# Layer 1 feed-forward: re-timed Scalar-engine work (sum of squares, quantisation to levels) and a later context load

A Trainium2 kernel in raw Bass, reviewed for correctness before it was run.

## The reference

~~~python
import numpy as np
import jax
import jax.numpy as jnp
def _softmax(x, axis=-1):
    return jax.nn.softmax(x, axis=axis)
def _gelu(x):
    return jax.nn.gelu(x, approximate=True)
def _silu(x):
    return jax.nn.silu(x)
def _sigmoid(x):
    return jax.nn.sigmoid(x)
def _layernorm(x, axis=-1, eps=1e-05):
    m = jnp.mean(x, axis=axis, keepdims=True)
    v = jnp.var(x, axis=axis, keepdims=True)
    return (x - m) / jnp.sqrt(v + eps)
def _scatter_add(tgt, idx, src, axis=0):
    return tgt.at[idx].add(src)
def _segment_sum(src, seg, n):
    return jax.ops.segment_sum(src, seg, n)
kernel_name = 'mk_xattn_ffn_d2_seqx_r4_64bb9f'
def setup_inputs(seed: int=0):
    np.random.seed(seed)
    _w = jnp.asarray
    def _rec_inputs():
        import jax
        import jax.numpy as jnp
        _rk = jax.random.key(seed)
        x = 7.22e-05 + 1 * jax.random.normal(jax.random.fold_in(_rk, 1), (8, 256, 512), jnp.float32)
        _lenS = 256 - jax.random.randint(jax.random.fold_in(_rk, 7), (8,), 0, max(1, 256 // 4) + 1, jnp.int32)
        _lenS2 = 256 - jax.random.randint(jax.random.fold_in(_rk, 8), (8,), 0, max(1, 256 // 4) + 1, jnp.int32)
        _ctx_2048P = jax.random.normal(jax.random.fold_in(_rk, 11), (8, 16, 512), jnp.float32)
        _ctx_2048c = jax.random.dirichlet(jax.random.fold_in(_rk, 511), 0.3 * jnp.ones((16,), jnp.float32), (8, 256))
        _ctx_2048t = jnp.einsum('bsk,bkd->bsd', _ctx_2048c, _ctx_2048P)
        _ctx_2048t = _ctx_2048t * jax.lax.rsqrt(jnp.mean(jnp.square(_ctx_2048t)) + 1e-12) * 0.953939
        ctx_2048 = -0.000514642 + 1.00011 * (_ctx_2048t + 0.3 * jax.random.normal(jax.random.fold_in(_rk, 611), (8, 256, 512), jnp.float32))
        return (x, ctx_2048)
    x, ctx_2048 = _rec_inputs()
    def _L0_xattn_setup():
        import jax, jax.numpy as jnp
        import numpy as np
        HIDDEN = 512
        NUM_HEADS = 16
        NUM_KV_HEADS = 4
        HEAD_DIM = 128
        ROPE_THETA = 10000.0
        EPS = 1e-06
        def rms_norm(x, w, eps=EPS):
            var = jnp.mean(jnp.square(x), axis=-1, keepdims=True)
            return x * jax.lax.rsqrt(var + eps) * w
        def rope_cache(L, head_dim, theta, dtype):
            inv_freq = 1.0 / theta ** (jnp.arange(0, head_dim, 2, dtype=jnp.float32) / head_dim)
            t = jnp.arange(L, dtype=jnp.float32)
            freqs = jnp.outer(t, inv_freq)
            emb = jnp.concatenate([freqs, freqs], -1)
            cos = jnp.cos(emb).astype(dtype)[None, :, None, :]
            sin = jnp.sin(emb).astype(dtype)[None, :, None, :]
            return (cos, sin)
        def rotate_half(x):
            x1, x2 = jnp.split(x, 2, axis=-1)
            return jnp.concatenate([-x2, x1], axis=-1)
        key = jax.random.key(seed)
        ks = jax.random.split(key, 10)
        B, L, T = (2, 512, 128)
        q_out = NUM_HEADS * HEAD_DIM
        kv_out = NUM_KV_HEADS * HEAD_DIM
        s = lambda fan_in: 1.0 / np.sqrt(fan_in)
        return {'x': jax.random.normal(ks[0], (B, L, HIDDEN), jnp.float32), 'h_ctx_kv': jax.random.normal(ks[1], (B, T, HIDDEN), jnp.float32), 'wq': jax.random.normal(ks[2], (HIDDEN, q_out), jnp.float32) * s(HIDDEN), 'wk': jax.random.normal(ks[3], (HIDDEN, kv_out), jnp.float32) * s(HIDDEN), 'wv': jax.random.normal(ks[4], (HIDDEN, kv_out), jnp.float32) * s(HIDDEN), 'wo': jax.random.normal(ks[5], (q_out, HIDDEN), jnp.float32) * s(q_out), 'wk_ctx': jax.random.normal(ks[6], (HIDDEN, kv_out), jnp.float32) * s(HIDDEN), 'wv_ctx': jax.random.normal(ks[7], (HIDDEN, kv_out), jnp.float32) * s(HIDDEN), 'q_norm_w': jnp.ones((HEAD_DIM,), jnp.float32), 'k_norm_w': jnp.ones((HEAD_DIM,), jnp.float32)}
    _L0_xattn_all = _L0_xattn_setup()
    _L0_xattn_in = {k: v for k, v in _L0_xattn_all.items() if k in ('wq', 'wk', 'wv', 'wo', 'wk_ctx', 'wv_ctx', 'q_norm_w', 'k_norm_w')}
    del _L0_xattn_all
    def _L0_ffn_setup():
        import jax, jax.numpy as jnp
        import numpy as np
        EPS = 1e-05
        Q_MAX = 127.0
        def _quant_weight(w):
            gamma = jnp.mean(jnp.abs(w)) + EPS
            wq = jnp.clip(jnp.round(w / gamma), -1.0, 1.0) * gamma
            return w + jax.lax.stop_gradient(wq - w)
        def _quant_act(x):
            scale = Q_MAX / jnp.clip(jnp.max(jnp.abs(x), axis=-1, keepdims=True), EPS)
            xq = jnp.clip(jnp.round(x * scale), -Q_MAX - 1.0, Q_MAX) / scale
            return x + jax.lax.stop_gradient(xq - x)
        def bitlinear(x, w):
            return jnp.einsum('bsi,oi->bso', _quant_act(x), _quant_weight(w))
        key = jax.random.key(seed)
        k1, k2, k3 = jax.random.split(key, 3)
        B, S, d_model, d_ff = (4, 512, 512, 2048)
        x = jax.random.normal(k1, (B, S, d_model), dtype=jnp.float32)
        w1 = jax.random.normal(k2, (d_ff, d_model), dtype=jnp.float32) * 0.02
        w2 = jax.random.normal(k3, (d_model, d_ff), dtype=jnp.float32) * 0.02
        return {'x': x, 'w1': w1, 'w2': w2}
    _L0_ffn_all = _L0_ffn_setup()
    _L0_ffn_in = {k: v for k, v in _L0_ffn_all.items() if k in ('w1', 'w2')}
    del _L0_ffn_all
    def _L1_xattn_setup():
        import jax, jax.numpy as jnp
        import numpy as np
        key = jax.random.key(seed)
        k = jax.random.split(key, 6)
        B, S, D, NKV = (4, 1024, 512, 64)
        inv = D ** (-0.5)
        return {'x': jax.random.normal(k[0], (B, S, D), jnp.float32), 'W_qkv': jax.random.normal(k[1], (3 * D, D), jnp.float32) * inv, 'W_o': jax.random.normal(k[2], (D, D), jnp.float32) * inv, 'beta_q': jnp.array(1.0, jnp.float32), 'beta_k': jnp.array(1.0, jnp.float32), 'gate': jnp.array(0.0, jnp.float32), 'log_tau': jnp.array(0.0, jnp.float32), 'K_mem': jax.random.normal(k[3], (B, NKV, D), jnp.float32), 'V_mem': jax.random.normal(k[4], (B, NKV, D), jnp.float32), 'clip_k': 54}
    _L1_xattn_all = _L1_xattn_setup()
    _L1_xattn_in = {k: v for k, v in _L1_xattn_all.items() if k in ('W_qkv', 'W_o', 'beta_q', 'beta_k', 'gate', 'log_tau')}
    del _L1_xattn_all
    def _L1_ffn_setup():
        import jax, jax.numpy as jnp
        import numpy as np
        EPS = 1e-05
        RMS_EPS = 1e-06
        def activation_quant(x, num_bits=8):
            qn = -2 ** (num_bits - 1)
            qp = 2 ** (num_bits - 1) - 1
            xf = x.astype(jnp.float32)
            s = qp / jnp.clip(jnp.max(jnp.abs(xf), axis=-1, keepdims=True), EPS, None)
            return (jnp.clip(jnp.round(xf * s), qn, qp) / s).astype(x.dtype)
        def weight_quant(w):
            wf = w.astype(jnp.float32)
            s = 1.0 / jnp.clip(jnp.mean(jnp.abs(wf)), EPS, None)
            return (jnp.clip(jnp.round(wf * s), -1.0, 1.0) / s).astype(w.dtype)
        def bit_linear(x, w):
            qx = x + jax.lax.stop_gradient(activation_quant(x) - x)
            qw = w + jax.lax.stop_gradient(weight_quant(w) - w)
            return jnp.einsum('bsh,oh->bso', qx, qw)
        def rms_norm(x, weight, eps=RMS_EPS):
            xf = x.astype(jnp.float32)
            var = jnp.mean(xf * xf, axis=-1, keepdims=True)
            return weight * (xf * jax.lax.rsqrt(var + eps)).astype(x.dtype)
        key = jax.random.key(seed)
        k1, k2, k3, k4 = jax.random.split(key, 4)
        B, S, H, I = (2, 512, 512, 2048)
        scale = 1.0 / np.sqrt(H)
        return {'x': jax.random.normal(k1, (B, S, H), dtype=jnp.float32), 'w_gate': jax.random.normal(k2, (I, H), dtype=jnp.float32) * scale, 'w_up': jax.random.normal(k3, (I, H), dtype=jnp.float32) * scale, 'w_down': jax.random.normal(k4, (H, I), dtype=jnp.float32) * (1.0 / np.sqrt(I)), 'ln_weight': jnp.ones((I,), dtype=jnp.float32)}
    _L1_ffn_all = _L1_ffn_setup()
    _L1_ffn_in = {k: v for k, v in _L1_ffn_all.items() if k in ('w_gate', 'w_up', 'w_down', 'ln_weight')}
    del _L1_ffn_all
    return {'x': x, 'ctx_2048': ctx_2048, 'L0_xattn_wq': _L0_xattn_in['wq'], 'L0_xattn_wk': _L0_xattn_in['wk'], 'L0_xattn_wv': _L0_xattn_in['wv'], 'L0_xattn_wo': _L0_xattn_in['wo'], 'L0_xattn_wk_ctx': _L0_xattn_in['wk_ctx'], 'L0_xattn_wv_ctx': _L0_xattn_in['wv_ctx'], 'L0_xattn_q_norm_w': _L0_xattn_in['q_norm_w'], 'L0_xattn_k_norm_w': _L0_xattn_in['k_norm_w'], 'L0_ffn_w1': _L0_ffn_in['w1'], 'L0_ffn_w2': _L0_ffn_in['w2'], 'L1_xattn_W_qkv': _L1_xattn_in['W_qkv'], 'L1_xattn_W_o': _L1_xattn_in['W_o'], 'L1_xattn_beta_q': _L1_xattn_in['beta_q'], 'L1_xattn_beta_k': _L1_xattn_in['beta_k'], 'L1_xattn_gate': _L1_xattn_in['gate'], 'L1_xattn_log_tau': _L1_xattn_in['log_tau'], 'L1_ffn_w_gate': _L1_ffn_in['w_gate'], 'L1_ffn_w_up': _L1_ffn_in['w_up'], 'L1_ffn_w_down': _L1_ffn_in['w_down'], 'L1_ffn_ln_weight': _L1_ffn_in['ln_weight']}
def reference(x, ctx_2048, L0_xattn_wq, L0_xattn_wk, L0_xattn_wv, L0_xattn_wo, L0_xattn_wk_ctx, L0_xattn_wv_ctx, L0_xattn_q_norm_w, L0_xattn_k_norm_w, L0_ffn_w1, L0_ffn_w2, L1_xattn_W_qkv, L1_xattn_W_o, L1_xattn_beta_q, L1_xattn_beta_k, L1_xattn_gate, L1_xattn_log_tau, L1_ffn_w_gate, L1_ffn_w_up, L1_ffn_w_down, L1_ffn_ln_weight):
    import jax
    import jax.numpy as jnp
    def _L0_xattn_ref(x, h_ctx_kv, wq, wk, wv, wo, wk_ctx, wv_ctx, q_norm_w, k_norm_w):
        import jax, jax.numpy as jnp
        import numpy as np
        HIDDEN = 512
        NUM_HEADS = 16
        NUM_KV_HEADS = 4
        HEAD_DIM = 128
        ROPE_THETA = 10000.0
        EPS = 1e-06
        def rms_norm(x, w, eps=EPS):
            var = jnp.mean(jnp.square(x), axis=-1, keepdims=True)
            return x * jax.lax.rsqrt(var + eps) * w
        def rope_cache(L, head_dim, theta, dtype):
            inv_freq = 1.0 / theta ** (jnp.arange(0, head_dim, 2, dtype=jnp.float32) / head_dim)
            t = jnp.arange(L, dtype=jnp.float32)
            freqs = jnp.outer(t, inv_freq)
            emb = jnp.concatenate([freqs, freqs], -1)
            cos = jnp.cos(emb).astype(dtype)[None, :, None, :]
            sin = jnp.sin(emb).astype(dtype)[None, :, None, :]
            return (cos, sin)
        def rotate_half(x):
            x1, x2 = jnp.split(x, 2, axis=-1)
            return jnp.concatenate([-x2, x1], axis=-1)
        B, L, _ = x.shape
        T = h_ctx_kv.shape[1]
        rep = NUM_HEADS // NUM_KV_HEADS
        q = (x @ wq).reshape(B, L, NUM_HEADS, HEAD_DIM)
        k = (x @ wk).reshape(B, L, NUM_KV_HEADS, HEAD_DIM)
        v = (x @ wv).reshape(B, L, NUM_KV_HEADS, HEAD_DIM)
        q = rms_norm(q, q_norm_w)
        k = rms_norm(k, k_norm_w)
        k_ctx = (h_ctx_kv @ wk_ctx).reshape(B, T, NUM_KV_HEADS, HEAD_DIM)
        v_ctx = (h_ctx_kv @ wv_ctx).reshape(B, T, NUM_KV_HEADS, HEAD_DIM)
        k_ctx = rms_norm(k_ctx, k_norm_w)
        cos, sin = rope_cache(L, HEAD_DIM, ROPE_THETA, x.dtype)
        q = q * cos + rotate_half(q) * sin
        k = k * cos + rotate_half(k) * sin
        k_full = jnp.concatenate([k_ctx, k], axis=1)
        v_full = jnp.concatenate([v_ctx, v], axis=1)
        k_full = jnp.repeat(k_full, rep, axis=2)
        v_full = jnpp_repeat = jnp.repeat(v_full, rep, axis=2)
        i = jnp.arange(L)[:, None]
        j = jnp.arange(L)[None, :]
        causal = jnp.where(j > i, -jnp.inf, 0.0).astype(x.dtype)
        mask = jnp.concatenate([jnp.zeros((L, T), x.dtype), causal], axis=1)
        scale = 1.0 / np.sqrt(HEAD_DIM)
        scores = jnp.einsum('blhd,bmhd->bhlm', q, k_full) * scale + mask
        probs = jax.nn.softmax(scores, axis=-1)
        out = jnp.einsum('bhlm,bmhd->blhd', probs, v_full)
        out = out.reshape(B, L, NUM_HEADS * HEAD_DIM)
        return out @ wo
    def _L0_ffn_ref(x, w1, w2):
        import jax, jax.numpy as jnp
        import numpy as np
        EPS = 1e-05
        Q_MAX = 127.0
        def _quant_weight(w):
            gamma = jnp.mean(jnp.abs(w)) + EPS
            wq = jnp.clip(jnp.round(w / gamma), -1.0, 1.0) * gamma
            return w + jax.lax.stop_gradient(wq - w)
        def _quant_act(x):
            scale = Q_MAX / jnp.clip(jnp.max(jnp.abs(x), axis=-1, keepdims=True), EPS)
            xq = jnp.clip(jnp.round(x * scale), -Q_MAX - 1.0, Q_MAX) / scale
            return x + jax.lax.stop_gradient(xq - x)
        def bitlinear(x, w):
            return jnp.einsum('bsi,oi->bso', _quant_act(x), _quant_weight(w))
        h = bitlinear(x, w1)
        h = jnp.square(jax.nn.relu(h))
        return bitlinear(h, w2)
    def _L1_xattn_ref(x, W_qkv, W_o, beta_q, beta_k, gate, log_tau, K_mem, V_mem, clip_k):
        import jax, jax.numpy as jnp
        import numpy as np
        D = x.shape[-1]
        scale = D ** (-0.5)
        qkv = x @ W_qkv.T
        Q = qkv[..., :D]
        alpha = jax.nn.sigmoid(gate)
        tau = jnp.exp(log_tau)
        coef = (alpha * beta_q + (1.0 - alpha) * beta_k) * scale * tau
        scores = coef * jnp.einsum('bsd,bnd->bsn', Q, K_mem)
        scores = scores - jnp.max(scores, axis=-1, keepdims=True)
        thr = jax.lax.top_k(scores, clip_k)[0][..., -1:]
        scores = jnp.where(scores < thr, -jnp.inf, scores)
        att = jax.nn.softmax(scores, axis=-1)
        out = jnp.einsum('bsn,bnd->bsd', att, V_mem)
        return out @ W_o.T
    def _L1_ffn_ref(x, w_gate, w_up, w_down, ln_weight):
        import jax, jax.numpy as jnp
        import numpy as np
        EPS = 1e-05
        RMS_EPS = 1e-06
        def activation_quant(x, num_bits=8):
            qn = -2 ** (num_bits - 1)
            qp = 2 ** (num_bits - 1) - 1
            xf = x.astype(jnp.float32)
            s = qp / jnp.clip(jnp.max(jnp.abs(xf), axis=-1, keepdims=True), EPS, None)
            return (jnp.clip(jnp.round(xf * s), qn, qp) / s).astype(x.dtype)
        def weight_quant(w):
            wf = w.astype(jnp.float32)
            s = 1.0 / jnp.clip(jnp.mean(jnp.abs(wf)), EPS, None)
            return (jnp.clip(jnp.round(wf * s), -1.0, 1.0) / s).astype(w.dtype)
        def bit_linear(x, w):
            qx = x + jax.lax.stop_gradient(activation_quant(x) - x)
            qw = w + jax.lax.stop_gradient(weight_quant(w) - w)
            return jnp.einsum('bsh,oh->bso', qx, qw)
        def rms_norm(x, weight, eps=RMS_EPS):
            xf = x.astype(jnp.float32)
            var = jnp.mean(xf * xf, axis=-1, keepdims=True)
            return weight * (xf * jax.lax.rsqrt(var + eps)).astype(x.dtype)
        h = jax.nn.silu(bit_linear(x, w_gate)) * bit_linear(x, w_up)
        h = rms_norm(h, ln_weight)
        return bit_linear(h, w_down)
    x = x + _L0_xattn_ref(_layernorm(x, axis=-1), ctx_2048, L0_xattn_wq, L0_xattn_wk, L0_xattn_wv, L0_xattn_wo, L0_xattn_wk_ctx, L0_xattn_wv_ctx, L0_xattn_q_norm_w, L0_xattn_k_norm_w)
    x = x + _L0_ffn_ref(_layernorm(x, axis=-1), L0_ffn_w1, L0_ffn_w2)
    x = x + _L1_xattn_ref(_layernorm(x, axis=-1), L1_xattn_W_qkv, L1_xattn_W_o, L1_xattn_beta_q, L1_xattn_beta_k, L1_xattn_gate, L1_xattn_log_tau, ctx_2048, ctx_2048, 54)
    x = x + _L1_ffn_ref(_layernorm(x, axis=-1), L1_ffn_w_gate, L1_ffn_w_up, L1_ffn_w_down, L1_ffn_ln_weight)
    return x
_drawn_inputs = setup_inputs
def setup_inputs(seed=0):
    import zlib
    import numpy as np
    out = dict(_drawn_inputs(seed))
    spreads = {'L0_xattn_q_norm_w': (1.0, 0.2),
     'L0_xattn_k_norm_w': (1.0, 0.2),
     'L1_ffn_ln_weight': (1.0, 0.2)}
    factors = {}
    for name, (base, spread) in spreads.items():
        noise = np.random.default_rng([zlib.crc32(name.encode()), seed]).standard_normal(out[name].shape)
        drawn = base * np.exp(spread * noise) if base else spread * noise
        out[name] = jnp.asarray(drawn.astype(out[name].dtype))
    for name, factor in factors.items():
        out[name] = (out[name] * factor).astype(out[name].dtype)
    return out
~~~

## The kernel before

This version passed the check below.

Parts that the change does not touch are left out, as marked.

~~~python
from contextlib import ExitStack
import numpy as np
import concourse.bass as bass
from concourse import mybir
F32 = mybir.dt.float32
F32R = mybir.dt.float32r
BF16 = mybir.dt.bfloat16
F16 = mybir.dt.float16
ALU = mybir.AluOpType
ACT = mybir.ActivationFunctionType
AX = mybir.AxisListType.X
NB = 8
NT = 16
D = 512
DH = 128
FF = 2048
SCALE = float(1.0 / np.sqrt(128))
TOPK = 54
MAGIC = 1536.0
MASK = -float(2.0 ** 126)
class Lane:
    def __init__(self, eng, name, sem):
# ... lines 23 to 27 left out
    def wait(self, *tokens):
        for t in tokens:
            if t is not None and self.seen.get(t[0], 0) < t[2]:
                self.seen[t[0]] = t[2]
                self.e.wait_ge(t[1], t[2])
# ... lines 33 to 45 left out
def block_kernel(nc, a, out):
    with ExitStack() as top:
        sem = lambda n: top.enter_context(nc.semaphore(n))
        V = Lane(nc.vector, "v", sem("s_v"))
        A = Lane(nc.scalar, "a", sem("s_a"))
        G = Lane(nc.gpsimd, "g", sem("s_g"))
        P = Lane(nc.tensor, "p", sem("s_p"))
        S = Lane(nc.sync, "s", sem("s_s"))
        slot = lambda n: Slot(n, sem("d_" + n))
        ot_dram = nc.dram_tensor("ot_scratch", (NT, 4, 128, 2, 512), F32, kind="Internal").ap()
        x2_dram = nc.dram_tensor("x2_scratch", (NT, 128, D), F32, kind="Internal").ap()
        def sb(stack, name, shape, dt):
            return stack.enter_context(nc.sbuf_tensor(name, shape, dt))
        banks = [top.enter_context(nc.psum_tensor(f"bank{i}", [128, 512], F32)) for i in range(4)]
        quad = top.enter_context(nc.psum_tensor("quad", [128, 4, 512], F32))
# ... lines 61 to 76 left out
        def split(raw, hi, lo, ready, hi_on):
            if hi_on == "a":
                A.wait(*ready)
                t = A.sig(nc.scalar.copy(hi, raw))
            else:
                V.wait(*ready)
                t = V.sig(nc.vector.tensor_copy(hi, raw))
# ... lines 84 to 88 left out
        def attention():
# ... lines 90 to 115 left out
            d_raw = [slot(f"raw{j}") for j in range(3)]
            free = [None] * 3
            n = 0
            for g in range(4):
                for src, dst, w in (("wkc", wkc, 1024), ("wkv", wkv, 1024), ("wq", wq, 2048)):
# ... lines 121 to 123 left out
                    r = raw[:, k, 0:w].rearrange("p (k n) -> p k n", k=4)
                    _, free[k] = split(r, dst[0][:, g, :, :], dst[1][:, g, :, :], [t], "a" if n % 2 else "v")
                    n += 1
            t_w = free[(n - 1) % 3]
# ... lines 128 to 136 left out
            PT = [sb(st, f"PT{j}", [128, 2, 512], F32R) for j in range(2)]
            OT = [sb(st, f"OT{j}", [128, 512], F32R) for j in range(2)]
# ... lines 139 to 143 left out
            ev = {}
            tb = {"free": None}
            st6 = small[:, 0:12]
            mv = small[:, 12:16]
# ... lines 148 to 160 left out
            def load(j):
# ... lines 162 to 164 left out
                S.wait(ev.get(("stg free", j - 2)))
                src = a["ctxT"][2 * b + k] if k < 2 else a["x"][2 * b + k - 2]
                ev["stg", j] = d_stg[j % 2].go(S, stg[:, j % 2, :], src)
            def ctx_tile(b, t):
# ... lines 169 to 172 left out
                A.wait(*ready)
                th = A.sig(nc.scalar.copy(hi, raw))
                G.wait(th, *ready)
                u = G.sig(nc.gpsimd.tensor_tensor(lo, raw, hi.bitcast(F32), ALU.subtract))
                ev["stg free", j] = ev["cT", b, t] = u
                load(j + 2)
            def ln_a(b, t):
# ... lines 180 to 183 left out
                V.wait(V.sig(nc.vector.bn_aggr(mv[:, 2 * t:2 * t + 2], st6[:, 6 * t:6 * t + 6])))
                G.wait(V.sig(nc.vector.tensor_scalar(ve[:, t:t + 1], mv[:, 2 * t + 1:2 * t + 2], 1e-5, None, ALU.add)))
                ev["ln rs", j] = rstd_of(ve[:, t:t + 1], rs[:, t:t + 1])
            def ln_b(b, t):
# ... lines 188 to 206 left out
            def kv_proj(bg, self_):
                b, g = divmod(bg, 4)
                src = xT if self_ else cT
                w = wkv if self_ else wkc
                P.wait(*([ev["xT", b, 0], ev["xT", b, 1]] if self_ else [ev["cT", b, 0], ev["cT", b, 1]]))
                P.wait(ev.get("bK free"))
                for t in range(2):
# ... lines 214 to 223 left out
                A.wait(tp, ev.get("sq free"))
                ta = A.sig(nc.scalar.activation(s2, kv[:, 0], ACT.Square))
                V.wait(ta)
                tr = V.sig(nc.vector.tensor_reduce(kss[:, 0:2], s2, AX, ALU.add))
# ... lines 228 to 249 left out
            def v_split(bg, self_):
                kv = bK[:].rearrange("p (t c n) -> p c t n", t=2, c=2)
                kt0 = 2 if self_ else 0
                vh = vv[0][:, bg % 2, kt0:kt0 + 2, :]
                vl = vv[1][:, bg % 2, kt0:kt0 + 2, :]
                prior = ev["pv done", 2 * bg - 3] if bg > 1 else None
                _, u = split(kv[:, 1], vh, vl, [ev["kv mm", bg, int(self_)], ev["kT psum"], prior], "a")
                ev["bK free"] = ev["v", bg, int(self_)] = u
            def k_turn(bg, self_):
                off = 256 if self_ else 0
                P.wait(ev["kn", bg, int(self_)])
                for t in range(2):
# ... lines 262 to 268 left out
                if self_:
                    _, u = split(kp, kh, kl, [tp, prior], "a")
                else:
                    A.wait(tp, prior)
                    t = A.sig(nc.scalar.activation(kh, kp, ACT.Copy, scale=kwcol[:]))
# ... lines 274 to 277 left out
            def q_proj(i):
# ... lines 279 to 288 left out
                A.wait(tp, ev.get("sq free"))
                ta = A.sig(nc.scalar.activation(sq[:], bQ[:], ACT.Square))
                V.wait(ta, ev.get("t1 free"), ev.get("t2 free"))
                q = bQ[:].rearrange("p (h n) -> p h n", h=4)
# ... lines 293 to 309 left out
            def q_turn(i):
# ... lines 311 to 318 left out
                V.wait(ev["qrs", i], ev.get(("exp", i - 2, 3)))
                ev["cq", i] = V.sig(nc.vector.tensor_scalar(cq[:, i % 2, :], qrs, SCALE, None, ALU.mult))
            def s_unit(i, h):
                bg, qt = divmod(i, 2)
# ... lines 323 to 335 left out
                tn = V.sig(nc.vector.tensor_tensor(nb[:, i % 2, h:h + 1], nm[:, i % 2, h:h + 1], cq[:, i % 2, h:h + 1],
                                                   ALU.mult))
                A.wait(tn, ev.get(("t mm", i - 2, 3 if qt else 2)), ev.get(("ri", i - 2, h)))
                ev["exp", i, h] = A.sig(nc.scalar.activation(Pt[i % 2][:, h, 0:n], bank[:, 0:n], ACT.Exp,
                                                             bias=nb[:, i % 2, h:h + 1], scale=cq[:, i % 2, h:h + 1],
                                                             accum_out=sm[:, i % 2, h:h + 1]))
            def s_norm(i, h):
                n = 384 + 128 * (i % 2)
# ... lines 344 to 379 left out
            def o_out(i):
                if i < 0:
                    return
                th, tl = split(bO[:], OT[0][:], OT[1][:], [ev["pv done", i], ev.get("ot")], "a")
                ev["bO free"] = tl
                b, g, qt = i // 8, i // 2 % 4, i % 2
                S.wait(th, tl)
                d_ot.go(S, ot_dram[2 * b + qt, g, :, 0, :], OT[0][:].bitcast(F32))
                ev["ot"] = d_ot.go(S, ot_dram[2 * b + qt, g, :, 1, :], OT[1][:].bitcast(F32))
            NBLK = 8 * NB
# ... lines 390 to 466 left out
        def ternary(name, raw, out3, gam, ready, clip):
            acc = gam[:, 4:8]
            A.wait(*ready)
            for c in range(4):
                t = A.sig(nc.scalar.activation(out3[:, c * 2048:c * 2048 + 2048], raw[:, c * 2048:c * 2048 + 2048],
                                               ACT.Abs, accum_out=acc[:, c:c + 1]))
            P.wait(t, *ready)
            t = P.sig(nc.tensor.matmul(banks[3][:, 0:4], ones[:], acc, start=True, stop=True))
            V.wait(t, *ready)
            V.wait(V.sig(nc.vector.tensor_reduce(gam[:, 3:4], banks[3][:, 0:4], AX, ALU.add)))
            op = ALU.max if clip else ALU.add
            V.wait(V.sig(nc.vector.tensor_scalar(gam[:, 0:1], gam[:, 3:4], 1.0 / (512 * 2048), 1e-5, ALU.mult, op)))
            V.sig(nc.vector.tensor_scalar(gam[:, 1:2], gam[:, 0:1], 0.5, None, ALU.mult))
            V.wait(V.sig(nc.vector.tensor_scalar(gam[:, 2:3], gam[:, 0:1], -0.5, None, ALU.mult)))
            for c in range(4):
                s = slice(c * 2048, c * 2048 + 2048)
                V.wait(V.sig(nc.vector.tensor_scalar(out3[:, s], raw[:, s], gam[:, 2:3], None, ALU.is_lt)))
                t = V.sig(nc.vector.scalar_tensor_tensor(out3[:, s], raw[:, s], gam[:, 1:2], out3[:, s],
                                                         ALU.is_gt, ALU.subtract))
            return t
        def quantise(x, amax, col, xh, ready):
            V.wait(*ready)
            V.wait(V.sig(nc.vector.tensor_scalar(col[:, 0:1], amax, 1e-5, None, ALU.max)))
            V.wait(V.sig(nc.vector.reciprocal(col[:, 1:2], col[:, 0:1])))
            V.wait(V.sig(nc.vector.tensor_scalar(col[:, 2:3], col[:, 1:2], 127.0, None, ALU.mult)))
            return V.sig(nc.vector.tensor_scalar(xh, x, col[:, 2:3], MAGIC, ALU.mult, ALU.add))
        def ffn0(start):
            st = ExitStack()
# ... lines 495 to 534 left out
            ev = {}
            tt = {0: None, 1: None}
            def loads(n):
                if n >= NT:
# ... lines 539 to 557 left out
            def norm(n):
# ... lines 559 to 564 left out
                V.wait(V.sig(nc.vector.bn_aggr(c[:, 6:8], c[:, 0:6])))
                G.wait(V.sig(nc.vector.tensor_scalar(c[:, 8:9], c[:, 7:8], 1e-5, None, ALU.add)))
                V.wait(rstd_of(c[:, 8:9], c[:, 9:10]))
                V.wait(V.sig(nc.vector.tensor_scalar(xn[:], x, c[:, 6:7], c[:, 9:10], ALU.subtract, ALU.mult)))
# ... lines 569 to 580 left out
            def up(n):
# ... lines 582 to 598 left out
                V.wait(V.sig(nc.vector.tensor_tensor(c[:, 18:19], c[:, 17:18], c[:, 17:18], ALU.mult)))
                V.wait(V.sig(nc.vector.tensor_scalar(c[:, 19:20], c[:, 18:19], 1e-5, None, ALU.max)))
                V.wait(V.sig(nc.vector.reciprocal(c[:, 20:21], c[:, 19:20])))
                V.wait(V.sig(nc.vector.tensor_scalar(c[:, 21:22], c[:, 20:21], 127.0, c[:, 16:17], ALU.mult, ALU.mult)))
# ... lines 603 to 607 left out
                ev["g", n] = t
                V.wait(t, ev.get(("ht", n - 1)))
                ev["hh", n] = V.sig(nc.vector.tensor_scalar(hh[:], vq[:], MAGIC, None, ALU.add))
            def h_turn(n):
                P.wait(ev["hh", n])
                for j in range(2):
# ... lines 614 to 620 left out
                    tt[j] = A.sig(nc.scalar.activation(hT[:, j * 1024:j * 1024 + 1024], bank, ACT.Copy, bias=-MAGIC))
                ev["ht", n] = t
                ev["hT", n] = tt[1]
            def down(n):
# ... lines 625 to 655 left out
        def layer1(start):
# ... lines 657 to 671 left out
            d_r = [slot("l_r0"), slot("l_r1")]
            free = [None, None]
            for n, (src, dst) in enumerate((("wg", wg), ("wu", wu), ("wd", wd))):
                k = n % 2
# ... lines 676 to 691 left out
            V.wait(t)
            V.wait(V.sig(nc.vector.tensor_scalar(co[:, 6:7], co[:, 4:5], 1.0, None, ALU.add)))
            V.wait(V.sig(nc.vector.reciprocal(co[:, 7:8], co[:, 6:7])))
            V.sig(nc.vector.tensor_scalar(co[:, 8:9], co[:, 7:8], -1.0, 1.0, ALU.mult, ALU.add))
# ... lines 696 to 718 left out
            h = sb(st, "bh", [128, 2048], F32)
            hw = sb(st, "bhw", [128, 2048], F32)
            junk = sb(st, "junk", [128, 512], BF16)
            hh = sb(st, "bhh", [128, 2048], F16)
            hT = sb(st, "bhT", [128, 2048], BF16)
# ... lines 724 to 733 left out
            ev = {}
            fr = {"bT": None, "A0": None, "A1": None, "bM": None}
            queues = {}
            rank = {}
# ... lines 738 to 741 left out
            def pull(key):
                cost = next(queues[key], None)
                if cost is None:
                    del queues[key]
                    return 100
                return cost
            def fill(budget, but=None):
                while budget > 0:
                    two = sorted((k for k in queues if k != but), key=lambda k: (rank[k], k[1]))[:2]
                    if not two:
                        return
                    turns[0] += 1
                    budget -= pull(two[turns[0] % len(two)])
            def finish(key):
                while key in queues:
                    pull(key)
                    if key in queues:
                        fill(1, key)
            def col(n):
                return cl[:, n // 2 % 5, n % 2, :]
            def row(n):
                return xs[:, n // 2 % 5, n % 2, :]
            def loads(b):
                if b >= NB:
                    return
                for t in range(2):
                    n = 2 * b + t
                    S.wait(ev.get(("out", n - 10)))
                    ev["x", n] = d_x[n % 10].go(S, row(n), x2_dram[n])
            def ctx(b, c):
                if b < 0 or b >= NB:
                    return
                src, dst = (("ctxT", kT), ("ctx", vv))[c]
                for t in range(2):
                    S.wait(ev.get(("cn free", c, t)))
                    tl = d_c[2 * c + t].go(S, cn[:, c, t, :], a[src][2 * b + t])
                    if c == 0:
                        r = cn[:, 0, t, :].rearrange("p (k n) -> p k n", k=4)
                        d0, d1 = (dst[j][:, :, t * 128:t * 128 + 128] for j in range(2))
                        prior = ev.get(("s mm", 2 * b - 1))
                    else:
                        r = cn[:, 1, t, :]
                        d0, d1 = (dst[j][:, t, :] for j in range(2))
                        prior = ev.get(("o mm", b - 1))
                    A.wait(tl, prior)
                    th = A.sig(nc.scalar.copy(d0, r))
                    G.wait(tl, th)
                    u = G.sig(nc.gpsimd.tensor_tensor(d1, r, d0.bitcast(F32), ALU.subtract))
                    ev["cn free", c, t] = ev["ctx", b, c] = u
            def stats(x, ready, c):
                V.wait(*ready)
# ... lines 793 to 797 left out
                V.wait(t)
                G.wait(V.sig(nc.vector.tensor_scalar(c[:, 8:9], c[:, 7:8], 1e-5, None, ALU.add)))
                t = rstd_of(c[:, 8:9], c[:, 9:10])
                yield 80
                V.wait(t)
            def xa(n):
                c = col(n)
                x = row(n)
                yield from stats(x, [ev["x", n]], c)
# ... lines 807 to 841 left out
            def xc(n):
                b, t = divmod(n, 2)
                P.wait(ev["qT", b], ev["ctx", b, 0], fr[f"A{t}"])
                i = 0
                for p, q in ((0, 0), (1, 0), (0, 1)):
# ... lines 847 to 854 left out
            def topk(n):
                t = n % 2
                c = col(n)
                s = sc[:, t, :]
                w = wk[:, t, :]
# ... lines 860 to 862 left out
                V.wait(tm)
                tn = V.sig(nc.vector.tensor_scalar(c[:, 32:33], c[:, 16:17], -1.0, None, ALU.mult))
                A.wait(ev["sc", n], tn, ev.get(("p turn", n // 2 - 1)))
                ev["exp", n] = A.sig(nc.scalar.activation(pm[:, t, :], s, ACT.Exp, bias=c[:, 32:33]))
                yield 80
# ... lines 868 to 877 left out
                k = 24 + (TOPK - 49)
                tm = V.sig(nc.vector.tensor_scalar(c[:, 33:34], c[:, k:k + 1], c[:, 16:17], None, ALU.subtract))
                yield 80
                V.wait(tm)
# ... lines 882 to 884 left out
                tm = V.sig(nc.vector.scalar_tensor_tensor(pm[:, t, :], w, 1.0, pm[:, t, :], ALU.mult, ALU.mult,
                                                          accum_out=c[:, 34:35]))
                yield 340
                V.wait(tm)
# ... lines 889 to 892 left out
                                                            ALU.mult, ALU.mult))
            def xd(b):
                P.wait(ev["pm", 2 * b], ev["pm", 2 * b + 1], fr["bT"])
                for k in range(2):
                    for t in range(2):
                        o = k * 256 + t * 128
                        m = nc.tensor.transpose(bT[:, o:o + 128], pm[:, t, k * 128:k * 128 + 128], idf[:])
                tp = P.sig(m)
                ev["p turn", b] = tp
                _, u = split(bT[:].rearrange("p (k n) -> p k n", k=2), pT[0][:], pT[1][:],
                             [tp, ev.get(("o mm", b - 1))], "a")
                fr["bT"] = ev["pT", b] = u
            def xe(b):
                P.wait(ev["pT", b], ev["ctx", b, 1])
                for j in range(2):
                    P.wait(fr[f"A{j}"])
                    for mm in range(2):
                        m0 = (2 * j + mm) * 128
                        n = 0
                        for p, q in ((0, 0), (1, 0), (0, 1)):
                            for k in range(2):
                                m = nc.tensor.matmul(bA[j][:, mm * 256:mm * 256 + 256], vv[p][:, k, m0:m0 + 128],
                                                     pT[q][:, k, :], start=(n == 0), stop=(n == 5))
                                n += 1
                    tp = P.sig(m)
                    d = [oT[i][:, 2 * j:2 * j + 2, :] for i in range(2)]
                    _, u = split(bA[j][:].rearrange("p (m n) -> p m n", m=2), d[0], d[1],
                                 [tp, ev.get(("y mm", 2 * b - 1))], "a")
                    fr[f"A{j}"] = ev["oT", b] = u
                    fill(300)
                ev["o mm", b] = tp
            def xf(n):
                b, t = divmod(n, 2)
                P.wait(ev["oT", b], fr[f"A{t}"])
                i = 0
                for p, q in ((0, 0), (1, 0), (0, 1)):
                    for k in range(4):
                        m = nc.tensor.matmul(bA[t][:], oT[p][:, k, t * 128:t * 128 + 128], wo[q][:, k, :],
                                             start=(i == 0), stop=(i == 11))
                        i += 1
                tp = P.sig(m)
                ev["y mm", n] = tp
                V.wait(tp)
                fr[f"A{t}"] = ev["x3", n] = V.sig(nc.vector.tensor_tensor(row(n), bA[t][:], row(n), ALU.add))
            def fa(n):
                c = col(n)
                x = row(n)
                yield from stats(x, [ev["x3", n]], c)
                t = V.sig(nc.vector.tensor_scalar(fn[:], x, c[:, 6:7], c[:, 9:10], ALU.subtract, ALU.mult))
                yield 460
                V.wait(t)
                t = V.sig(nc.vector.tensor_reduce(c[:, 10:11], fn[:], AX, ALU.max, apply_absolute_value=True))
                yield 600
                V.wait(t)
                t = V.sig(nc.vector.tensor_scalar(c[:, 11:12], c[:, 10:11], 1e-5, None, ALU.max))
                yield 80
                V.wait(t)
                t = V.sig(nc.vector.reciprocal(c[:, 12:13], c[:, 11:12]))
                V.sig(nc.vector.tensor_scalar(c[:, 36:37], c[:, 11:12], 1.0 / 127, gam[:, 0, 0:1], ALU.mult, ALU.mult))
                ev["cg", n] = V.sig(nc.vector.tensor_scalar(c[:, 37:38], c[:, 11:12], 1.0 / 127, gam[:, 1, 0:1],
                                                            ALU.mult, ALU.mult))
                V.wait(t)
                t = V.sig(nc.vector.tensor_scalar(c[:, 13:14], c[:, 12:13], 127.0, None, ALU.mult))
                yield 80
                V.wait(t, ev.get(("xt", n - 1)))
                ev["xh", n] = V.sig(nc.vector.tensor_scalar(xh[:], fn[:], c[:, 13:14], MAGIC, ALU.mult, ALU.add))
            def fa_turn(n):
                P.wait(ev["xh", n], fr["bT"])
                bank = bT[:].bitcast(F16)
                for k in range(4):
                    m = nc.tensor.transpose(bank[:, k * 128:k * 128 + 128], xh[:, k * 128:k * 128 + 128], idh[:])
                tp = P.sig(m)
                ev["xt", n] = tp
                A.wait(tp, ev.get(("g mm", n - 1)))
                fr["bT"] = ev["xq", n] = A.sig(nc.scalar.activation(xq[:], bank[:, 0:512], ACT.Copy, bias=-MAGIC))
            def fb(n, hook, count):
                c = col(n)
                P.wait(ev["xq", n])
                for j in range(4):
                    if j in hook:
                        hook[j]()
                    u = 2 * (j % 2)
                    s = slice(j * 512, j * 512 + 512)
                    P.wait(ev.get(("gu", u)))
                    for w, o in ((wg, 0), (wu, 1)):
                        for k in range(4):
                            m = nc.tensor.matmul(quad[:, u + o, :], xq[:, k * 128:k * 128 + 128],
                                                 w[:, k * 2048 + j * 512:k * 2048 + j * 512 + 512],
                                                 start=(k == 0), stop=(k == 3))
                        tp = P.sig(m)
                        if o == 0:
                            A.wait(tp, ev["cg", n], ev.get(("gu", u)))
                            ta = A.sig(nc.scalar.activation(sg[:, j % 2, :], quad[:, u, :], ACT.Silu,
                                                            scale=c[:, 36:37]))
                    V.wait(tp, ta, ev.get(("ssq", n - 1, j)), ev.get(("hw", n - 1, j)))
                    th = ev["gu", u] = V.sig(nc.vector.scalar_tensor_tensor(h[:, s], quad[:, u + 1, :], c[:, 37:38],
                                                                            sg[:, j % 2, :], ALU.mult, ALU.mult))
                    G.wait(th, ev.get(("hh", n - 1)))
                    ev["hw", n, j] = G.sig(nc.gpsimd.tensor_tensor(hw[:, s], h[:, s], lnw[:, s], ALU.mult))
                    A.wait(th)
                    ev["ssq", n, j] = A.sig(nc.scalar.activation(junk[:], h[:, s], ACT.Square,
                                                                 accum_out=c[:, 44 + j:45 + j]))
                    fill(count)
                    if j:
                        hmax(n, j - 1)
                ev["g mm", n] = tp
            def hmax(n, j):
                c = col(n)
                V.wait(ev["hw", n, j])
                ev["hmax", n] = V.sig(nc.vector.tensor_reduce(c[:, 40 + j:41 + j], hw[:, j * 512:j * 512 + 512], AX,
                                                              ALU.max, apply_absolute_value=True))
            def fc(n):
                c = col(n)
                V.wait(ev["ssq", n, 3])
                t = V.sig(nc.vector.tensor_reduce(c[:, 48:49], c[:, 44:48], AX, ALU.add))
                yield 80
                V.wait(t)
                t = V.sig(nc.vector.tensor_scalar(c[:, 49:50], c[:, 48:49], 1.0 / 2048, 1e-6, ALU.mult, ALU.add))
                G.wait(t)
                tr = rstd_of(c[:, 49:50], c[:, 50:51])
                yield 80
                hmax(n, 3)
                yield 600
                V.wait(ev["hmax", n])
                t = V.sig(nc.vector.tensor_reduce(c[:, 51:52], c[:, 40:44], AX, ALU.max))
                yield 80
                V.wait(t, tr)
                t = V.sig(nc.vector.tensor_scalar(c[:, 52:53], c[:, 51:52], c[:, 50:51], 1e-5, ALU.mult, ALU.max))
                yield 80
                V.wait(t)
                t = V.sig(nc.vector.reciprocal(c[:, 53:54], c[:, 52:53]))
                V.sig(nc.vector.tensor_scalar(c[:, 55:56], c[:, 52:53], 1.0 / 127, gam[:, 2, 0:1], ALU.mult, ALU.mult))
                yield 80
                V.wait(t)
                t = V.sig(nc.vector.tensor_scalar(c[:, 54:55], c[:, 53:54], 127.0, c[:, 50:51], ALU.mult, ALU.mult))
                A.wait(t, ev["hw", n, 3], ev.get(("ht", n - 1, 1)))
                for j in range(2):
                    s = slice(j * 1024, j * 1024 + 1024)
                    ev["hh", n, j] = ev["hh", n] = A.sig(nc.scalar.activation(hh[:, s], hw[:, s], ACT.Copy,
                                                                              bias=MAGIC, scale=c[:, 54:55]))
            def turn(n, j):
                which = ("bT", "bM")[j]
                P.wait(ev["hh", n, j], fr[which])
                bank = (bT, bM)[j][:].bitcast(F16)
                for k in range(8):
                    m = nc.tensor.transpose(bank[:, k * 128:k * 128 + 128],
                                            hh[:, (8 * j + k) * 128:(8 * j + k) * 128 + 128], idh[:])
                tp = ev["ht", n, j] = P.sig(m)
                A.wait(tp, ev.get(("down", n - 1)))
                fr[which] = ev["hT", n, j] = A.sig(nc.scalar.activation(hT[:, j * 1024:j * 1024 + 1024], bank,
                                                                       ACT.Copy, bias=-MAGIC))
            def down(n):
                c = col(n)
                P.wait(ev["hT", n, 0], ev["hT", n, 1], fr["bM"])
                for k in range(16):
                    m = nc.tensor.matmul(bM[:], hT[:, k * 128:k * 128 + 128], wd[:, k * 512:k * 512 + 512],
                                         start=(k == 0), stop=(k == 15))
                ev["down", n] = P.sig(m)
                V.wait(ev["down", n])
                x = row(n)
                fr["bM"] = V.sig(nc.vector.scalar_tensor_tensor(x, bM[:], c[:, 55:56], x, ALU.mult, ALU.add))
                S.wait(fr["bM"])
                ev["out", n] = d_o[n % 10].go(S, out[n], x)
            loads(0)
            loads(1)
            ctx(0, 0)
            for t in range(2):
                start_q(("xa", t), xa(t), 0)
            for t in range(2):
                finish(("xa", t))
                xa_turn(t)
            for s in range(NB + 3):
                x_, o_, f_ = s < NB, 1 <= s <= NB, 2 <= s <= NB + 1
                o = s - 1
                n = 2 * (s - 2)
                m1 = n - 1
                g_ = 0 <= m1 < NT
                if f_:
                    start_q(("fa", n + 1), fa(n + 1), 3)
                    fb(n, {2: lambda: turn(m1, 0), 3: lambda: turn(m1, 1)} if g_ else {}, 700)
                elif g_:
                    turn(m1, 0)
                    turn(m1, 1)
                if g_:
                    down(m1)
                loads(s + 2)
                if f_:
                    start_q(("fc", n), fc(n), 2)
                fill(2700)
                if s + 1 < NB:
                    for t in range(2):
                        start_q(("xa", 2 * s + 2 + t), xa(2 * s + 2 + t), 4)
                def between():
                    if o_:
                        finish(("tk", 2 * o))
                        finish(("tk", 2 * o + 1))
                        xd(o)
                if x_:
                    xb(s, between)
                else:
                    between()
                if o_:
                    xe(o)
                if f_:
                    finish(("fc", n))
                ctx(s, 1)
                if x_:
                    xc(2 * s)
                    fill(1200)
                    xc(2 * s + 1)
                    start_q(("tk", 2 * s), topk(2 * s), 5)
                    start_q(("tk", 2 * s + 1), topk(2 * s + 1), 5)
                if f_:
                    finish(("fa", n + 1))
                    fa_turn(n + 1)
                if s + 1 < NB:
                    finish(("xa", 2 * s + 2))
                    xa_turn(2 * s + 2)
                if o_:
                    xf(2 * o)
                    start_q(("fa", 2 * o), fa(2 * o), 0)
                fill(1900)
                if s + 1 < NB:
                    finish(("xa", 2 * s + 3))
                    xa_turn(2 * s + 3)
                if o_:
                    xf(2 * o + 1)
                fill(1900)
                for t in range(2):
                    rank["tk", 2 * s + t] = 1
                if f_:
                    fb(n + 1, {1: lambda: turn(n, 0), 2: lambda: turn(n, 1)}, 700)
                    start_q(("fc", n + 1), fc(n + 1), 0)
                ctx(s + 1, 0)
                if o_:
                    finish(("fa", 2 * o))
                    fa_turn(2 * o)
                if f_:
                    fill(1500)
                    down(n)
                    finish(("fc", n + 1))
            assert not queues
            S.wait(*[ev["out", n] for n in range(NT)])
            st.close()
        t = attention()
        ones = sb(top, "ones", [128, 128], F32)
        V.wait(*t)
        P.wait(V.sig(nc.vector.memset(ones[:], 1.0)))
        t = ffn0(t)
        layer1(t)
def kernel(**inputs):
    import concourse.bacc as _bacc
    from concourse.bass_utils import run_bass_kernel_spmd as _run
    f = {k: np.asarray(v) for k, v in inputs.items()}
    c = np.ascontiguousarray
    x = f["x"].reshape(NT, 128, D)
    ctx = f["ctx_2048"].reshape(NT, 128, D)
    inv = (1.0 / np.float32(10000.0) ** (np.arange(0, 128, 2, dtype=np.float32) / np.float32(128))).astype(np.float32)
    fr = np.outer(np.arange(256, dtype=np.float32), inv).astype(np.float32)
    cos = np.cos(fr).astype(np.float32)
    sin = np.sin(fr).astype(np.float32)
    cosf = np.concatenate([cos, cos], 1).reshape(2, 128, 128)
    sinf = np.concatenate([-sin, sin], 1).reshape(2, 128, 128)
    qw, kw = f["L0_xattn_q_norm_w"], f["L0_xattn_k_norm_w"]
    row = lambda w: np.broadcast_to(w[None], (128, 128))
    swap = lambda w: np.concatenate([w[64:], w[:64]])
    rope = np.stack([cosf[0], cosf[1], sinf[0], sinf[1], row(qw), row(swap(qw)), row(kw), row(swap(kw))], 1)
    kmaj = lambda w, k: w.reshape(k, 128, -1).transpose(1, 0, 2)
    grp = lambda w, n: w.reshape(4, 128, 4, n).transpose(2, 1, 0, 3)
    pair = lambda p, q: np.concatenate([grp(p, 128), grp(q, 128)], 3).reshape(4, 128, 1024)
    tri = np.where(np.arange(128)[None] > np.arange(128)[:, None], np.float32(MASK), np.float32(0))
    arrays = {
        "x": x,
        "ctx": ctx,
        "ctxT": ctx.reshape(NT, 128, 4, 128).transpose(0, 3, 2, 1).reshape(NT, 128, 512),
        "ident": np.eye(128, dtype=np.float32),
        "mask": tri.astype(np.float32),
        "kw_col": kw.reshape(128, 1),
        "rope": rope,
        "wq": grp(f["L0_xattn_wq"], 512).reshape(4, 128, 2048),
        "wkv": pair(f["L0_xattn_wk"], f["L0_xattn_wv"]),
        "wkc": pair(f["L0_xattn_wk_ctx"], f["L0_xattn_wv_ctx"]),
        "wo": f["L0_xattn_wo"].reshape(4, 4, 128, 512).transpose(0, 2, 1, 3).reshape(4, 128, 2048),
        "w1": kmaj(f["L0_ffn_w1"].T, 4).reshape(128, 8192),
        "w2": kmaj(f["L0_ffn_w2"].T, 16).reshape(128, 8192),
        "wg": kmaj(f["L1_ffn_w_gate"].T, 4).reshape(128, 8192),
        "wu": kmaj(f["L1_ffn_w_up"].T, 4).reshape(128, 8192),
        "wd": kmaj(f["L1_ffn_w_down"].T, 16).reshape(128, 8192),
        "aq": kmaj(f["L1_xattn_W_qkv"][:512].T, 4).reshape(128, 2048),
        "ao": kmaj(f["L1_xattn_W_o"].T, 4).reshape(128, 2048),
        "lnw": np.broadcast_to(f["L1_ffn_ln_weight"][None], (128, 2048)),
        "scal": np.broadcast_to(np.stack([f["L1_xattn_beta_q"], f["L1_xattn_beta_k"], f["L1_xattn_gate"],
                                          f["L1_xattn_log_tau"]]).reshape(1, 4), (128, 4)),
    }
    arrays = {f"in_{k}": c(v) for k, v in arrays.items()}
    nc = _bacc.Bacc("TRN2", target_bir_lowering=False, num_devices=1)
    aps = {k[3:]: nc.dram_tensor(k, v.shape, mybir.dt.from_np(v.dtype), kind="ExternalInput").ap()
           for k, v in arrays.items()}
    out = nc.dram_tensor("out_0", (NT, 128, D), F32, kind="ExternalOutput").ap()
    block_kernel(nc, aps, out)
    r = _run(nc, [arrays], core_ids=[0])
    return r.results[0]["out_0"].reshape(8, 256, 512)
~~~

## The change

The change shortens the Scalar engine's stalls in the second feed-forward block. Each sum-of-squares activation but a tile's last is held back until the next slice's Silu has been issued, so it no longer waits for the Vector product at once. The two activations that turn `hw` into integer levels leave the `fc` generator and become `levels(n)`, issued either behind the first Silu of the following tile or at a fixed point in the step. The key load `ctx(s + 1, 0)` moves behind `fa_turn(2 * o)`, so the transposed activations reach `xq` sooner.

~~~diff
--- before.py
+++ after.py
@@ -964,9 +964,9 @@
                 tp = P.sig(m)
                 ev["xt", n] = tp
                 A.wait(tp, ev.get(("g mm", n - 1)))
                 fr["bT"] = ev["xq", n] = A.sig(nc.scalar.activation(xq[:], bank[:, 0:512], ACT.Copy, bias=-MAGIC))
-            def fb(n, hook, count):
+            def fb(n, hook, count, first=None):
                 c = col(n)
                 P.wait(ev["xq", n])
                 for j in range(4):
                     if j in hook:
@@ -983,20 +983,26 @@
                         if o == 0:
                             A.wait(tp, ev["cg", n], ev.get(("gu", u)))
                             ta = A.sig(nc.scalar.activation(sg[:, j % 2, :], quad[:, u, :], ACT.Silu,
                                                             scale=c[:, 36:37]))
+                            if j:
+                                square(n, j - 1)
+                            elif first:
+                                first()
                     V.wait(tp, ta, ev.get(("ssq", n - 1, j)), ev.get(("hw", n - 1, j)))
                     th = ev["gu", u] = V.sig(nc.vector.scalar_tensor_tensor(h[:, s], quad[:, u + 1, :], c[:, 37:38],
                                                                             sg[:, j % 2, :], ALU.mult, ALU.mult))
                     G.wait(th, ev.get(("hh", n - 1)))
                     ev["hw", n, j] = G.sig(nc.gpsimd.tensor_tensor(hw[:, s], h[:, s], lnw[:, s], ALU.mult))
-                    A.wait(th)
-                    ev["ssq", n, j] = A.sig(nc.scalar.activation(junk[:], h[:, s], ACT.Square,
-                                                                 accum_out=c[:, 44 + j:45 + j]))
                     fill(count)
                     if j:
                         hmax(n, j - 1)
+                square(n, 3)
                 ev["g mm", n] = tp
+            def square(n, j):
+                A.wait(ev["gu", 2 * (j % 2)], ev.get("junk"))
+                ev["junk"] = ev["ssq", n, j] = A.sig(nc.scalar.activation(junk[:], h[:, j * 512:j * 512 + 512], ACT.Square,
+                                                             accum_out=col(n)[:, 44 + j:45 + j]))
             def hmax(n, j):
                 c = col(n)
                 V.wait(ev["hw", n, j])
                 ev["hmax", n] = V.sig(nc.vector.tensor_reduce(c[:, 40 + j:41 + j], hw[:, j * 512:j * 512 + 512], AX,
@@ -1024,9 +1030,12 @@
                 V.sig(nc.vector.tensor_scalar(c[:, 55:56], c[:, 52:53], 1.0 / 127, gam[:, 2, 0:1], ALU.mult, ALU.mult))
                 yield 80
                 V.wait(t)
                 t = V.sig(nc.vector.tensor_scalar(c[:, 54:55], c[:, 53:54], 127.0, c[:, 50:51], ALU.mult, ALU.mult))
-                A.wait(t, ev["hw", n, 3], ev.get(("ht", n - 1, 1)))
+                ev["quant", n] = t
+            def levels(n):
+                c = col(n)
+                A.wait(ev["quant", n], ev["hw", n, 3], ev.get(("ht", n - 1, 1)))
                 for j in range(2):
                     s = slice(j * 1024, j * 1024 + 1024)
                     ev["hh", n, j] = ev["hh", n] = A.sig(nc.scalar.activation(hh[:, s], hw[:, s], ACT.Copy,
                                                                               bias=MAGIC, scale=c[:, 54:55]))
@@ -1068,10 +1077,12 @@
                 m1 = n - 1
                 g_ = 0 <= m1 < NT
                 if f_:
                     start_q(("fa", n + 1), fa(n + 1), 3)
-                    fb(n, {2: lambda: turn(m1, 0), 3: lambda: turn(m1, 1)} if g_ else {}, 700)
+                    fb(n, {2: lambda: turn(m1, 0), 3: lambda: turn(m1, 1)} if g_ else {}, 700,
+                       (lambda: levels(m1)) if g_ else None)
                 elif g_:
+                    levels(m1)
                     turn(m1, 0)
                     turn(m1, 1)
                 if g_:
                     down(m1)
@@ -1094,8 +1105,9 @@
                 if o_:
                     xe(o)
                 if f_:
                     finish(("fc", n))
+                    levels(n)
                 ctx(s, 1)
                 if x_:
                     xc(2 * s)
                     fill(1200)
@@ -1122,12 +1134,12 @@
                     rank["tk", 2 * s + t] = 1
                 if f_:
                     fb(n + 1, {1: lambda: turn(n, 0), 2: lambda: turn(n, 1)}, 700)
                     start_q(("fc", n + 1), fc(n + 1), 0)
-                ctx(s + 1, 0)
                 if o_:
                     finish(("fa", 2 * o))
                     fa_turn(2 * o)
+                ctx(s + 1, 0)
                 if f_:
                     fill(1500)
                     down(n)
                     finish(("fc", n + 1))
~~~

## The check

The check is the build for the chip, then a run in the instruction-level simulator with its race detector on. The run must end, and the outputs must be finite and agree with the reference within bounds. The ways it can end:

A. it passes
B. a data race: two accesses to the same memory (SBUF, PSUM or DRAM) that nothing orders, a PSUM bank conflict among them
C. a semaphore race: a wait that different increments can meet, or an increment or clear that is not ordered with a wait and can change what the wait sees
D. deadlock or hang: instructions wait on each other for ever, whether the build finds the cycle, the simulator stops, or the run times out
E. NaN or inf turns up in an output or on the way
F. wrong values: finite, but they differ from the reference by more than the check allows
G. a read of memory that was never written or still holds another tile's data, or an access out of bounds
H. the build refuses the kernel: no space, an operand or instruction that the hardware rules do not allow, or a check of the builder such as low-precision accumulation
I. the chip stops the program with an error

## The review, before the run

The most exposed places are the buffers whose ordering used to follow from the old Scalar order: `junk`, `h`, `hw` and `hh`.

**Deadlock.** Every wait takes a token already stored by an earlier emission, and each engine runs its stream in order. The Python emission order is therefore a valid execution order, provided no lookup raises or returns stale data. `ev["quant", n]` is read directly:
- For `levels(n)`, `finish(("fc", n))` stands on the line before.
- For `levels(m1)` inside `fb(n)`, m1 = 2s-5 is the previous step's n+1. Its `fc` was drained by that step's closing `finish(("fc", n + 1))`.
- At s=2, m1=-1 and `first` is None. At s=10, `levels(15)` precedes both turns.

**`ev["gu", ...]` in `square`.** `square(n, j - 1)` runs in trip j before trip j stores its own token. Trip j writes key 2*(j%2), while the call reads 2*((j-1)%2). It therefore sees the product of trip j-1. The final `square(n, 3)` reads key 2, stored by trip 3.

**`junk`, write after write on the Scalar engine.** Formerly square j+1 waited for a product that waited for Silu j+1, issued after square j. Now Silu j+1 precedes square j, so that chain is lost. `A.wait(..., ev.get("junk"))` replaces it with the previous square's own token, across tiles too.

**`c[:, 44:48]`.** `fc` waits only for `ev["ssq", n, 3]`. The `junk` chain puts squares 0 to 2 before it, and that token is emitted before `start_q(("fc", n), ...)`.

**`h`.** The next tile's Vector write waits for `ssq(n-1, j)` and `hw(n-1, j)`, covering both readers. All four squares of a tile are emitted before its `fb` returns, so neither lookup is missing after tile 0.

**`hw`.** This deserves the least trust. GpSimd overwrites it after `ev.get(("hh", n - 1))`, and a missing key would silently drop the wait. In `fb(n)`, `first()` runs in the `o == 0` branch of j=0, before that `G.wait`, so the key exists. In `fb(n + 1)`, `levels(n)` was emitted mid-step. The stored token is the second half's, so both reads are covered. The Vector reader `hmax(n-1, 3)` lies before `quant`, which `levels` waits for.

**`hh`.** `levels(n)` waits for `ht(n-1, 1)`. For even n, that turn was a hook at j=3 of `fb(n)`. For odd n, it was a hook at j=2 of `fb(n)` for the same odd tile. Both precede the call. Readers wait for `ev["hh", n, j]`: turns at j=2,3 follow `first()` at j=0, and turns at j=1,2 of `fb(n + 1)` follow `levels(n)`.

**`c[:, 54]` and `c[:, 55]`.** At step s, `levels(m1)` reads column slot (s-3)%5. The `xa` work started then uses (s+1)%5, a different slot. Column 55 is written before the `quant` token; the chain through levels, turn and down still orders its read.

**`sg` and `quad`.** Silu j waits for `gu` of j-2, the Vector reader of that `sg` half. The Tensor engine waits for the same token before refilling `quad`. Square touches no PSUM, and `ta` is not overwritten by the nested calls.

**`ctx(s + 1, 0)`.** Its prior is `s mm` of 2s+1, emitted in `xc(2s+1)` of the same step. The consumer `xc` runs next step. `fa_turn` shares neither `kT` nor `cn` with it, and `bT` still goes through `fr["bT"]`.

**Semaphores.** Each lane counts its own signals. A wait on the engine's own token follows a pattern already used as `V.wait(V.sig(...))`.

**Queues.** `fc` now ends after storing `quant`, with the same yields. `fill` and `finish` drain it as before, and `assert not queues` still holds.

**Numerics, shapes and space.** The operands, scales and dtypes are the same, and there is no new allocation. `square` and `levels` are closures defined before the first call.

The remaining doubt lies in left-out lines, for instance another user of `junk`.

A 0.93, B 0.03, C 0.005, D 0.01, E 0.003, F 0.012, G 0.004, H 0.005, I 0.001

Forecast: A

## The result

The version passed the check.

## An earlier try

An earlier version of this change failed with a data race:

~~~text
RaceCondition: Single-core race (core 0)
WRITE(junk) without proper synchronization with prior op WRITE(junk) which is Activation instruction #1028, but this WRITE is only synchronized with Activation instructions through #1027.
Prior Instruction I-17395 : ACT Activation wait:S[s_v]>=2454 out=[dt.bfloat16@junk_set:[[512, 128], [1, 512]], dt.float32@bcl_set+44:[[640, 128], [1, 1]]] in=[dt.float32@bh_set:[[2048, 128], [1, 512]], 0, 1, 0] func=ActivationFunctionType.Square  update:S[s_a]++1
Current Instruction I-17422 : ACT Activation out=[dt.bfloat16@junk_set:[[512, 128], [1, 512]], dt.float32@bcl_set+45:[[640, 128], [1, 1]]] in=[dt.float32@bh_set+512:[[2048, 128], [1, 512]], 0, 1, 0] func=ActivationFunctionType.Square  update:S[s_a]++1
~~~

From that version to this one:

~~~diff
--- before.py
+++ after.py
@@ -993,20 +993,20 @@
                                                                             sg[:, j % 2, :], ALU.mult, ALU.mult))
                     G.wait(th, ev.get(("hh", n - 1)))
                     ev["hw", n, j] = G.sig(nc.gpsimd.tensor_tensor(hw[:, s], h[:, s], lnw[:, s], ALU.mult))
                     fill(count)
                     if j:
                         hmax(n, j - 1)
                 square(n, 3)
                 ev["g mm", n] = tp
             def square(n, j):
-                A.wait(ev["gu", 2 * (j % 2)])
-                ev["ssq", n, j] = A.sig(nc.scalar.activation(junk[:], h[:, j * 512:j * 512 + 512], ACT.Square,
+                A.wait(ev["gu", 2 * (j % 2)], ev.get("junk"))
+                ev["junk"] = ev["ssq", n, j] = A.sig(nc.scalar.activation(junk[:], h[:, j * 512:j * 512 + 512], ACT.Square,
                                                              accum_out=col(n)[:, 44 + j:45 + j]))
             def hmax(n, j):
                 c = col(n)
                 V.wait(ev["hw", n, j])
                 ev["hmax", n] = V.sig(nc.vector.tensor_reduce(c[:, 40 + j:41 + j], hw[:, j * 512:j * 512 + 512], AX,
                                                               ALU.max, apply_absolute_value=True))
             def fc(n):
                 c = col(n)
                 V.wait(ev["ssq", n, 3])
~~~

## Why

**`junk`, decided by the earlier try.** The version without the second token in `square` failed on `WRITE(junk)` after `WRITE(junk)`. The accumulator offsets +44 and +45 and the inputs at `bh_set` and `bh_set+512` identify the pair as squares 0 and 1 of one tile. Counting the Scalar stream in `fb` explains the numbers. Trip 1 emits Silu 1 and then, on the next lines, `square(n, j - 1)`, which is square 0. That fits #1027 for Silu 1 and #1028 for square 0.

For square 1 the earlier `square` asked for one token, `ev["gu", 2 * (j % 2)]`, the Vector product of trip 1, and that product had waited for `ta`, which is Silu 1. The message prints no wait on square 1 itself, which fits `Lane.wait` skipping a count that the lane had already waited for. The chain reaches #1027 and stops one short.

Before the change, square j stood behind `A.wait(th)`. The product behind `th` had waited for Silu j, which came after square j-1 in the stream, so the chain covered the previous square without any line about `junk`. Issuing Silu j before square j-1 removed that cover.

The passing version differs from the failing one only in `ev.get("junk")` and in storing `ev["junk"]`. The missing wait was therefore the whole fault there. The key carries no tile number, so it also links square 3 of one tile to square 0 of the next. Nothing printed reads `junk`: the order was missing on a buffer that only takes discarded output, and the check still refused it.

**`ev["gu", ...]` inside `square`.** The keys alternate between 0 and 2. The call `square(n, j - 1)` stands before trip j stores its own token and reads the other key, so it finds the product of trip j-1. Calling `square(n, j - 2)` there would find the same key still holding the product of trip j-2, but one slip further the key would name another trip (not run).

**`hw`.** GpSimd overwrites it after `G.wait(th, ev.get(("hh", n - 1)))`. The lookup uses `.get`, so a token not yet stored drops the wait silently. In `fb(n)`, `first()` runs in the `o == 0` branch of trip 0, ahead of that line. For `fb(n + 1)`, `levels(n)` was emitted after `finish(("fc", n))`. Moving `levels(m1)` below the first `G.wait` would have left the previous tile's levels unprotected against the overwrite (not run).

**`hh`.** `levels` waits for `ev.get(("ht", n - 1, 1))`. For even n that turn is the trip 3 hook of `fb(n)`. For odd n it is the trip 2 hook of the same tile's `fb`. Both are emitted before the call.

**`quant`.** It is read without `.get`, so calling `levels` before its `fc` is drained would stop the build at the lookup. `finish(("fc", n))` and the closing `finish(("fc", n + 1))` drain it. Column 55 is written before column 54, so the `quant` token covers both: column 54 for `levels`, and column 55 for `down`, through levels, turn and matmul.

**`ctx(s + 1, 0)`.** Its own waits on `cn free` and on `s mm` go with it. In the printed lines `fa_turn` shares no buffer with it.

**Not settled.** No run shows whether the new order is faster. Nothing isolates the `levels` move or the `ctx` move; the pass covers them only together, and several waits stand in left-out lines.

## On a chip

The pass does not show that the Scalar engine stalls less on a chip, which was the aim, and no timing is shown. The Trainium skill's page "ScalarE: Activation LUTs" puts a switch to a different table set at about 2.7 µs. The same page puts copy in every set. Whether Silu and Square share one is not shown, and the old order alternated them too, so the cost of the new interleaving is open.

## The review in hindsight

The forecast was right. The deciding step was the paragraph on `junk`: "Now Silu j+1 precedes square j, so that chain is lost", followed by the line that replaces it. The earlier try failed on exactly this link, one instruction short, so the review had identified both the ordering that the move destroyed and its repair. Its account of `hw` also went to the right detail, a `.get` that would silently drop a wait, and closed it by emission order.

For `c[:, 44:48]` the review says "The `junk` chain puts squares 0 to 2 before it", which holds for this version. The tool's wording, "synchronized with Activation instructions through #1027", suggests that the detector takes a wait on one count to cover all earlier Activation instructions, so it might have accepted the accumulators without that chain. No run shows this.

The review gave least trust to `hw`, while the one demonstrated weak spot was `junk`. It had closed `junk` with a line of code, so the ranking cost nothing.

## What to carry to other kernels

When an instruction is moved later in its engine's stream, list every ordering that its old position gave for free, including write after write on a scratch output that nobody reads. Follow the chain through the other engine and note the exact instruction it reaches: here it ended at the Silu just before the square that mattered. When the Scalar engine writes one buffer repeatedly, check that some wait covers the previous write, and add a token for the buffer if none does: the earlier try shows that the race detector did not accept program order alone there.
